# A change to a kernel

A Trainium2 kernel in raw Bass. Each change is traced through the code before it is run; then its result is given, and at the end why.

## The inputs

From the reference program:

~~~python
kernel_name = 'mk_decoder_preln_d1_seqx_r4_2f26c4'
~~~

The reference program's inputs, by name, type and shape:

~~~text
x: float32 [1, 2048, 256]
ctx_1024: float32 [1, 1601, 256]
L0_attn_W_qkv: float32 [256, 768]
L0_attn_b_qkv: float32 [768]
L0_attn_ln_w: float32 [256]
L0_attn_ln_b: float32 [256]
L0_xattn_Wq: float32 [256, 256]
L0_xattn_bq: float32 [256]
L0_xattn_Wk: float32 [256, 256]
L0_xattn_bk: float32 [256]
L0_xattn_Wv: float32 [256, 256]
L0_xattn_bv: float32 [256]
L0_xattn_Wo: float32 [256, 256]
L0_xattn_bo: float32 [256]
L0_ffn_Wq: float32 [256, 256]
L0_ffn_bq: float32 [256]
L0_ffn_Wk: float32 [256, 256]
L0_ffn_bk: float32 [256]
L0_ffn_Wv: float32 [256, 256]
L0_ffn_bv: float32 [256]
L0_ffn_Wo: float32 [256, 256]
L0_ffn_bo: float32 [256]
L0_ffn_router_w: float32 [256, 1]
L0_ffn_router_b: float32 [1]
L0_ffn_W1: float32 [4, 256, 1024]
L0_ffn_b1: float32 [4, 1024]
L0_ffn_W2: float32 [4, 1024, 256]
L0_ffn_b2: float32 [4, 256]
L0_ffn_ln1_g: float32 [256]
L0_ffn_ln1_b: float32 [256]
L0_ffn_ln2_g: float32 [256]
L0_ffn_ln2_b: float32 [256]
~~~

## The kernel

This version passes the check below. Parts that the changes do not touch are left out, as marked.

~~~python
import concourse.bass as bass
from concourse import mybir
from contextlib import ExitStack
def decoder_layer_kernel(nc, io, out):
    fp32, fp16, i32 = mybir.dt.float32, mybir.dt.float16, mybir.dt.int32
    ALU = mybir.AluOpType
    ACT = mybir.ActivationFunctionType
    AX = mybir.AxisListType
    P = 128
    T, C = io["x"].shape[1:]
    S_CTX = io["ctx_1024"].shape[1]
    NT = T // P
    KC = C // P
    GRP = 4
    NG = NT // GRP
    QG = GRP * P
# ... lines 17 to 19 left out
    H, D = 16, C // 16
    SLOT = 64
    MROW = 3 * D
# ... lines 23 to 25 left out
    with ctx:
# ... lines 27 to 32 left out
        k_op = sb("k_op", [P, H // 2, T], fp16)
        v_aug = sb("v_aug", [P, NT, H, 2 * D])
        q_arena = sb("q_arena", [P, NT * H * SLOT // 2])
# ... lines 36 to 42 left out
        ROWS = ["xattn_bq", "xattn_bk", "xattn_bv", "xattn_bo", "ffn_bq", "ffn_bk", "ffn_bv", "ffn_bo",
                "ffn_router_w", "ffn_ln1_g", "ffn_ln1_b", "ffn_ln2_g", "ffn_ln2_b"]
        rows = sb("rows", [P, len(ROWS), C])
        def row(name, n=1):
            i = ROWS.index(name)
            return rows[:, i:i + n, :].rearrange("p n c -> p (n c)")
        ident = sb("ident", [P, P])
        ident16 = sb("ident16", [P, P], fp16)
# ... lines 51 to 55 left out
        E, F = io["L0_ffn_W1"].shape[0], io["L0_ffn_W1"].shape[2]
# ... lines 57 to 70 left out
        q_op = q_arena[:, :].bitcast(fp16).rearrange("p (a t) -> p a t", a=H // 2)
        q_tok = sb("q_tok", [P, 2, H, SLOT], fp16)
# ... lines 73 to 81 left out
        xT = carve(p_arena, 512, 2, KC, P)
        s_pair = [ctx.enter_context(nc.psum_tensor(f"s_pair{i}", [P, 1024], fp32)) for i in range(2)]
        singles = [ctx.enter_context(nc.psum_tensor(f"bank{i}", [P, 512], fp32)) for i in range(4, 8)]
        def bank(i):
            return s_pair[i // 2][:, (i % 2) * 512:(i % 2 + 1) * 512] if i < 4 else singles[i - 4][:, :]
# ... lines 87 to 101 left out
        def tile_at(t, stage, n):
            if isinstance(t, int) and not 0 <= t - stage < n:
                return None
            return t - stage
        def some(t, least=1):
            return not isinstance(t, int) or t >= least
# ... lines 108 to 113 left out
        def norm_apply(dve, i, ring, source, dest, steps, count, roots):
# ... lines 115 to 117 left out
            dve.tensor_scalar(dest, source, mean_var[:, ring, 0:1], rstd[:, ring:ring + 1],
                              ALU.subtract, ALU.mult).then_inc(steps, 1)
        def band_tensor(pe):
# ... lines 121 to 123 left out
            def tick(t, r):
                if (i := tile_at(t, 3, NT)) is not None:
                    pe.wait_ge(s["band_st"], i + 1)
                    if some(i):
                        pe.wait_ge(s["band_out"], 5 * i)
                    q, prev = (r - 3) % 4, (r - 4) % 4
                    pe.matmul(bank(7)[:, 0:C], band_st[:, q % 2, 0:P], band_v[:, q, :], start=True, stop=False)
                    pe.matmul(bank(7)[:, 0:C], band_st[:, q % 2, P:2 * P], band_v[:, prev, :],
                              start=False, stop=True).then_inc(s["band_av"], 1)
                if (i := tile_at(t, 2, NT)) is not None:
                    pe.wait_ge(s["band_qkv"], 2 * i + 2)
                    if some(i):
                        pe.wait_ge(s["band_st"], i)
                    q, prev = (r - 2) % 4, (r - 3) % 4
                    for part, keys in ((0, q), (1, prev)):
                        for k in range(KC):
                            last = pe.matmul(bank(6)[:, part * P:(part + 1) * P], band_qk[:, keys, KC + k, :],
                                             band_qk[:, q, k, :], start=k == 0, stop=k == KC - 1)
                    last.then_inc(s["band_s"], 1)
                if (i := tile_at(t, 1, NT)) is not None:
                    pe.wait_ge(s["band_xT"], i + 1)
                    if some(i - 1):
                        pe.wait_ge(s["band_qkv"], 2 * (i - 1))
                    q = (r - 1) % 2
                    for f in range(4):
                        for k in range(KC):
                            pe.matmul(bank(2 + q)[:, f * P:(f + 1) * P], w_band[:, k, f * P:(f + 1) * P], xT[:, q, k, :],
                                      start=k == 0, stop=k == KC - 1)
                    for k in range(KC):
                        last = pe.matmul(bank(4 + q)[:, 0:C], xT[:, q, k, :], w_band[:, k, 2 * C:3 * C],
                                         start=k == 0, stop=k == KC - 1)
                    last.then_inc(s["band_qkv_ps"], 1)
                if (i := tile_at(t, 0, NT)) is not None:
                    pe.wait_ge(s["band_ln"], 4 * i + 4)
                    if some(i - 1):
                        pe.wait_ge(s["band_xT"], i - 1)
                    q = r % 2
                    for k in range(KC):
                        last = pe.transpose(bank(q)[:, k * P:(k + 1) * P], xin[:, q, k * P:(k + 1) * P], ident[:, :])
                    last.then_inc(s["band_xT_ps"], 1)
            ticks(pe, NT, 3, tick)
        def band_scalar(act):
            act.wait_ge(s["const"], 1)
            def tick(t, r):
                if (i := tile_at(t, 3, NT)) is not None:
                    norm_root(act, 2 + (r - 3) % 2, s["band_out"], 5 * i, s["band_root"])
                if (i := tile_at(t, 0, NT)) is not None:
                    norm_root(act, r % 2, s["band_ln"], 4 * i, s["band_ln_root"])
                    act.wait_ge(s["band_xT_ps"], i + 1)
                    if some(i - 1):
                        act.wait_ge(s["band_qkv_ps"], i - 1)
                    act.activation(xT[:, r % 2, :, :], bank(r % 2)[:, 0:C].rearrange("p (k t) -> p k t", k=KC),
                                   ACT.Copy).then_inc(s["band_xT"], 1)
            ticks(act, NT, 3, tick)
        def band_vector(dve):
# ... lines 179 to 181 left out
            def tick(t, r):
                if isinstance(t, int) and t == GRP - 1:
                    dve.wait_ge(s["ld_x"], 16)
                o = bank(7)[:, 0:C]
# ... lines 186 to 194 left out
                if (i := tile_at(t, 2, NT)) is not None:
                    dve.wait_ge(s["band_s"], i + 1)
                    if some(i - 1):
                        dve.wait_ge(s["band_av"], i - 1)
                    dve.tensor_tensor(band_st[:, (r - 2) % 2, :], bank(6)[:, 0:2 * P], band_mask[:, :],
# ... lines 200 to 204 left out
                if (i := tile_at(t, 3, NT)) is not None:
# ... lines 206 to 213 left out
                    dve.scalar_tensor_tensor(x_sb[:, i, :], band_tmp[:, q3, :], rstd[:, ring:ring + 1], x_sb[:, i, :],
                                             ALU.mult, ALU.add).then_inc(s["band_out"], 1)
                if (i := tile_at(t, 0, NT)) is not None:
                    if some(i - 1):
                        dve.wait_ge(s["band_xT_ps"], i - 1)
                    norm_apply(dve, i, r % 2, x_sb[:, i, :], xin[:, r % 2, :], s["band_ln"], 4 * i, s["band_ln_root"])
                if (i := tile_at(t, 1, NT)) is not None:
                    q = (r - 1) % 4
                    dve.wait_ge(s["band_qkv_ps"], i + 1)
                    dve.tensor_tensor(band_qk[:, q, :, :], bank(2 + q % 2).rearrange("p (f t) -> p f t", f=4),
                                      bqk_col[:, :].unsqueeze(2).broadcast_to([P, 4, P]), ALU.add).then_inc(s["band_qkv"], 1)
                    dve.tensor_tensor(band_v[:, q, :], bank(4 + q % 2)[:, 0:C], band_rows[:, 0, :],
                                      ALU.add).then_inc(s["band_qkv"], 1)
            ticks(dve, NT, 3, tick)
        def band_gpsimd(pool):
            pool.wait_ge(s["ld_band"], 16 * 5)
            def tick(t, r):
                if (i := tile_at(t, 1, NT)) is not None:
                    pool.wait_ge(s["band_ln"], 4 * i + 4)
                    pool.tensor_tensor(x_sb[:, i, :], x_sb[:, i, :], band_rows[:, 2, :], ALU.add).then_inc(s["band_xb"], 1)
            ticks(pool, NT, 1, tick)
        def weights_tensor(pe):
# ... lines 236 to 238 left out
            for w in range(4):
                for k in range(KC):
                    for o in range(KC):
                        last = pe.transpose(bank(w)[:, k * C + o * P:k * C + (o + 1) * P],
                                            w_xraw[:, w, o, k * P:(k + 1) * P], ident[:, :])
                last.then_inc(s["xw_ps"], 1)
        def weights_scalar(act):
            for w, dest in enumerate((w_xq[:, :, :], w_xkv[:, :, 0:C], w_xkv[:, :, C:2 * C], w_xo[:, :, :])):
                act.wait_ge(s["xw_ps"], w + 1)
                act.activation(dest, bank(w).rearrange("p (k n) -> p k n", k=KC), ACT.Copy).then_inc(s["xw"], 1)
        HEAD = 6
        qk32 = carve(p_arena, 1024, 2, 2 * C)
        k_tok = carve(p_arena, 2048, 2, H * SLOT // 2)
        k_tok = k_tok.rearrange("p a b -> p (a b)").bitcast(fp16).rearrange("p (a h s) -> p a h s", h=H, s=SLOT)
        at_in = carve(p_arena, 3072, 2, C)
        aT = carve(p_arena, 3584, 2, KC, P)
        class Stage:
            def __init__(self, name, tiles, weights, width, bias, has_q, has_kv, front=None, loaded=None, beside=False):
                self.name, self.tiles, self.weights, self.width = name, tiles, weights, width
                self.bias, self.has_q, self.has_kv, self.front, self.loaded = bias, has_q, has_kv, front, loaded
                self.f = 1 if front else 0
                self.s = {n: ctx.enter_context(nc.semaphore(f"{name}_{n}")) for n in (
                    "in0", "in1", "ln", "root", "xT_ps", "xT", "proj", "sum", "hi", "split", "copy", "kT", "kop", "qT", "qop",
                    "at", "aT_ps", "aT", "o_ps", "kept", "res", "res_bias")}
                self.xin, self.xT = (at_in, aT) if beside else (xin, xT)
                self.qk = qk32[:, :, C:2 * C] if beside else qk32
                self.xT_bank, self.proj_banks = (0, (1, 5)) if beside else (2, (3, 4))
            def rows(self, t):
                return CTX_LAST if self.loaded and isinstance(t, int) and t == NCT - 1 else P
# ... lines 268 to 294 stand in the diff
                    if some(i - 1):
                        pe.wait_ge(z["split"], i - 1)
                    for at in range(0, st.width, 512):
                        w = min(512, st.width - at)
                        dest = bank(st.proj_banks[q])[0:m, 0:w] if at == 0 else bank(5)[0:m, q * C:q * C + w]
                        for k in range(KC):
                            last = pe.matmul(dest, st.xT[:, q, k, 0:m], st.weights[:, k, at:at + w],
                                             start=k == 0, stop=k == KC - 1)
                    last.then_inc(z["proj"], 1)
                if (i := tile_at(t, f + 1, n)) is not None:
                    q, m = (r - f - 1) % 2, st.rows(i)
                    if st.loaded:
                        pe.wait_ge(z[f"in{q}"], 16 * half(i, r - f - 1) + 16)
                    else:
                        pe.wait_ge(z["ln"], 4 * i + 4)
                    if some(i):
                        pe.wait_ge(z["xT"], i)
                    for k in range(KC):
                        last = pe.transpose(bank(st.xT_bank)[:, k * P:k * P + m], st.xin[0:m, q, k * P:(k + 1) * P], ident[0:m, 0:m])
                    last.then_inc(z["xT_ps"], 1)
                if st.front and (i := tile_at(t, 1, n)) is not None:
                    pe.wait_ge(z["aT"], i + 1)
                    if some(i):
                        pe.wait_ge(z["res"], i)
                    for k in range(KC):
                        last = pe.matmul(bank(1)[:, 0:C], aT[:, (r - 1) % 2, k, :], st.front[:, k, :],
                                         start=k == 0, stop=k == KC - 1)
                    last.then_inc(z["o_ps"], 1)
                if st.front and (i := tile_at(t, 0, n)) is not None:
                    pe.wait_ge(z["at"], i + 1)
                    if some(i):
                        pe.wait_ge(z["aT"], i)
# ... lines 327 to 347 stand in the diff
                    if some(i - 1):
                        act.wait_ge(z["proj"], i - 1)
                    act.activation(st.xT[:, q, :, 0:m], bank(st.xT_bank)[:, 0:C].rearrange("p (k t) -> p k t", k=KC)[:, :, 0:m],
                                   ACT.Copy).then_inc(z["xT"], 1)
                if st.front and (i := tile_at(t, 0, n)) is not None:
                    act.wait_ge(z["aT_ps"], i + 1)
                    if some(i - 1):
                        act.wait_ge(z["o_ps"], i - 1)
                    act.activation(aT[:, r % 2, :, :], bank(0)[:, 0:C].rearrange("p (k t) -> p k t", k=KC),
                                   ACT.Copy).then_inc(z["aT"], 1)
                if (i := tile_at(t, f + 2, n)) is not None:
                    q, m = (r - f - 2) % 2, st.rows(i)
                    act.wait_ge(z["hi"], i + 1)
                    if st.has_q:
                        last = act.activation(q_tok[0:m, q, :, D:2 * D], q_tok[0:m, q, :, 0:D], ACT.Copy)
                    if st.has_kv:
                        last = act.activation(k_tok[0:m, q, :, 2 * D:3 * D], k_tok[0:m, q, :, 0:D], ACT.Copy)
# ... lines 365 to 370 stand in the diff
            ck = C if st.has_q else 0
            first = C * (st.has_q + st.has_kv)
            def tick(t, r):
                i, b = tile_at(t, f + 2, n), None if st.loaded else tile_at(t, f, n)
                if i is not None:
                    q, m = (r - f - 2) % 2, st.rows(i)
                    dve.wait_ge(z["proj"], i + 1)
                    dve.tensor_tensor(st.qk[0:m, q, 0:first], bank(st.proj_banks[q])[0:m, 0:first], row(st.bias, first // C)[0:m, :],
                                      ALU.add).then_inc(z["sum"], 1)
                if st.front and b is not None:
                    dve.wait_ge(z["o_ps"], b + 1)
                    dve.wait_ge(z["res_bias"], b + 1)
                    dve.tensor_tensor(x_sb[:, b, :], bank(1)[:, 0:C], x_sb[:, b, :], ALU.add).then_inc(z["res"], 1)
                    dve.wait_ge(z["res"], b + 1)
                if i is not None and st.has_kv:
                    v_ps = bank(5)[0:m, q * C:(q + 1) * C] if first == 2 * C else bank(st.proj_banks[q])[0:m, C:2 * C]
                    dve.tensor_tensor(v_aug[0:m, i, :, 0:D], v_ps.rearrange("p (h d) -> p h d", h=H),
                                      row(st.bias, 3)[0:m, first:first + C].rearrange("p (h d) -> p h d", h=H)
                                      if st.has_q else row(st.bias, 2)[0:m, C:2 * C].rearrange("p (h d) -> p h d", h=H),
                                      ALU.add)
                if b is not None:
                    dve.bn_stats(stat6[:, (r - f) % 2, :], x_sb[:, b, :]).then_inc(z["ln"], 1)
                    dve.wait_ge(z["ln"], 4 * b + 1)
                if i is not None:
                    dve.wait_ge(z["sum"], i + 1)
                    parts = []
                    if st.has_q:
                        if some(i - 1):
                            dve.wait_ge(z["qT"], i - 1)
                        parts.append((q_tok[0:m, q, :, :], 2 * D, st.qk[0:m, q, 0:C].rearrange("p (h d) -> p h d", h=H)))
                    if st.has_kv:
                        if some(i - 1):
                            dve.wait_ge(z["kT"], i - 1)
                        parts.append((k_tok[0:m, q, :, :], D, st.qk[0:m, q, ck:ck + C].rearrange("p (h d) -> p h d", h=H)))
                    for op, _, full in parts:
                        last = dve.tensor_copy(op[:, :, 0:D], full)
                    last.then_inc(z["hi"], 1)
                    dve.wait_ge(z["hi"], i + 1)
                    for op, lo, full in parts:
                        last = dve.tensor_tensor(op[:, :, lo:lo + D], full, op[:, :, 0:D], ALU.subtract)
                    last.then_inc(z["split"], 1)
                if not st.loaded and (i := tile_at(t, f, n)) is not None:
                    norm_aggr(dve, (r - f) % 2, z["ln"])
                    if some(i - 1):
                        dve.wait_ge(z["xT_ps"], i - 1)
                        if st.front:
                            dve.wait_ge(z["kept"], i - 1)
                    norm_apply(dve, i, (r - f) % 2, x_sb[:, i, :], st.xin[:, (r - f) % 2, :], z["ln"], 4 * i, z["root"])
            return tick
        def stage_gpsimd(pool, st):
            z, f, n = st.s, st.f, st.tiles
            def tick(t, r):
                if st.front and (i := tile_at(t, 0, n)) is not None:
                    if some(i - 1):
                        pool.wait_ge(z["aT_ps"], i - 1)
                    pool.tensor_tensor(x_sb[:, i, :], x_sb[:, i, :], row("xattn_bo"), ALU.add).then_inc(z["res_bias"], 1)
                    pool.tensor_copy(at_in[:, r % 2, :], attn_tok[:, i, :]).then_inc(z["at"], 1)
                if st.front and (i := tile_at(t, f + 1, n)) is not None:
                    pool.wait_ge(z["ln"], 4 * i + 4)
                    pool.tensor_tensor(src_sb[:, i, :], st.xin[:, (r - f - 1) % 2, :], row("ffn_bo"), ALU.add).then_inc(z["kept"], 1)
            ticks(pool, n, f + 3, tick, HEAD, 2)
        def half(i, r):
            return i // 2 if isinstance(i, int) else (i - r % 2) // 2
        def stage_sync(sp, st):
            z, n = st.s, st.tiles
            def tick(t, r):
                m = st.rows(t)
                if some(t - 1):
                    sp.wait_ge(z["xT_ps"], t - 1)
                sp.dma_start(xin[0:m, r % 2, :], st.loaded[bass.ds(t * P, m), :]).then_inc(z[f"in{r % 2}"], 16)
            ticks(sp, n, 0, tick, HEAD, 2)
        ctx_kv = Stage("ctx", NCT, w_xkv, 2 * C, "xattn_bk", has_q=False, has_kv=True, loaded=io["ctx_1024"][0])
        cross_q = Stage("xq", NT, w_xq, C, "xattn_bq", has_q=True, has_kv=False, beside=True)
        self_qkv = Stage("self", NT, w_fqkv, 3 * C, "ffn_bq", has_q=True, has_kv=True, front=w_xo)
# ... lines 445 to 453 left out
        BLOCKS = 4 * NG
        ITEMS = 32
        LEAD = 12
        RESULT_AT = 3
        nm_part = sb("nm_part", [P, 2, GRP, 4, 2])
        nm = sb("nm", [P, 2, GRP, 32], fp16)
        nm_T = sb("nm_T", [P, 2, GRP, 32], fp16)
        o_sb = sb("o_sb", [P, QG])
        rden = sb("rden", [P, GRP * 4])
        prob = carve(p_arena, 0, 8, QG)
        m_tile, score_bank, o_bank = s_pair, [bank(i) for i in range(4, 7)], bank(7)
        class Attention:
            def __init__(self, name, keys):
                self.tiles = [(i, min(P, keys - i * P)) for i in range(-(-keys // P))]
                self.n = len(self.tiles)
                self.width = -(-keys // 4)
# ... lines 470 to 493 stand in the diff
                b, (a, c, qt), slot = n // ITEMS, at.item(n), at.item_slot[n]
                if part == 0 and slot >= 2:
                    pe.wait_ge(z["m_free"], slot - 1)
                rows, pair, at_q = slice(SLOT * (a % 2), SLOT * (a % 2) + MROW), b % 4 * 2 + a // 2, b // 4 * QG + qt * P
                k0 = at.starts[2 * c + part]
                last = pe.matmul(m_tile[slot % 2][:, part * 512:part * 512 + at.width], q_op[rows, pair, at_q:at_q + P],
                                 k_op[rows, pair, k0:k0 + at.width], start=True, stop=True, tile_position=(SLOT * (a % 2), 0))
                if part == 1:
                    last.then_inc(z["m_ready"], 1)
            def score(b, kt, i):
                m, k, a = at.tiles[kt][1], 4 * (at.n * b + kt) + i, at.heads_at(b, kt)[i]
                if kt == 0 and i == 0:
                    pe.wait_ge(z["q_max"], 16 * 16 * (b + 1))
                if k >= 3:
                    pe.wait_ge(z["exp"], k - 2)
                rows, pair = slice(SLOT * (a % 2), SLOT * (a % 2) + MROW + 1), b % 4 * 2 + a // 2
                pe.matmul(score_bank[k % 3][0:m, :], k_op[rows, pair, kt * P:kt * P + m], q_op[rows, pair, b // 4 * QG:(b // 4 + 1) * QG],
                          start=True, stop=True, tile_position=(SLOT * (a % 2), 0)).then_inc(z["score"], 1)
            def sums(b, kt):
                m, unit = at.tiles[kt][1], at.n * b + kt
                pe.wait_ge(z["exp"], 4 * (unit + 1))
                if kt == 0 and b:
                    pe.wait_ge(z["o_sb"], b)
                for i, a in enumerate(at.heads_at(b, kt)):
                    last = pe.matmul(o_bank[32 * a:32 * a + 32, :], v_aug[0:m, kt, b % 4 * 4 + a, :],
                                     prob[0:m, (4 * unit + i) % 8, :], start=kt == 0, stop=kt == at.n - 1, tile_position=(0, 32 * a))
                last.then_inc(z["pv"], 1)
            def turn_sums(b):
                slot = at.result_slot[b]
                pe.wait_ge(z["m_free"], slot - 1)
                pe.wait_ge(z["o_sb"], b + 1)
# ... lines 525 to 549 stand in the diff
        def attention_scalar(act, at):
            z = at.s
            def read_sums(b):
                act.wait_ge(z["pv"], at.n * (b + 1))
                if b:
                    act.wait_ge(z["m_ready"], at.result_slot[b - 1] + 1)
                act.activation(o_sb[:, :], o_bank, ACT.Copy).then_inc(z["o_sb"], 1)
            for b in range(BLOCKS):
                for kt, m in at.tiles:
                    unit = at.n * b + kt
                    for i in range(4):
                        k = 4 * unit + i
                        act.wait_ge(z["score"], k + 1)
                        if i == 0 and unit >= 2:
                            act.wait_ge(z["pv"], unit - 1)
                        act.activation(prob[0:m, k % 8, :], score_bank[k % 3][0:m, :], ACT.Exp, scale=SCALE).then_inc(z["exp"], 1)
                    if kt == 0 and b:
                        read_sums(b - 1)
            read_sums(BLOCKS - 1)
        def attention_vector(dve, at):
            z = at.s
            def maximum(n):
                b, (a, c, qt), slot = n // ITEMS, at.item(n), at.item_slot[n]
                dve.wait_ge(z["m_ready"], slot + 1)
                dve.tensor_reduce(nm_part[:, b % 2, qt, a, c:c + 1],
                                  m_tile[slot % 2][:, :].rearrange("p (h k) -> p h k", h=2)[:, :, 0:at.width],
                                  AX.XY, ALU.max, negate=True).then_inc(z["m_free"], 1)
                if n % ITEMS == ITEMS - 1:
                    dve.wait_ge(z["m_free"], slot + 1)
                    dve.tensor_reduce(nm[:, b % 2, :, 0:4], nm_part[:, b % 2, :, :, :], AX.X, ALU.min).then_inc(z["nm"], 1)
                    dve.wait_ge(z["nm"], b + 1)
                    if b >= 2:
                        dve.wait_ge(z["q_max"], 16 * 16 * (b - 1))
                    dve.transpose(nm_T[:, b % 2, :, :].rearrange("p q r -> p (q r)"),
                                  nm[:, b % 2, :, :].rearrange("p q r -> p (q r)")).then_inc(z["nm_T"], 1)
            def result(b):
                slot = at.result_slot[b]
                turned = m_tile[slot % 2][:, 0:512].rearrange("p (q a d) -> p q a d", q=GRP, a=4)
                by_q = rden[:, :].rearrange("p (q a) -> p q a", a=4)
                dve.wait_ge(z["m_ready"], slot + 1)
                if b:
                    dve.wait_ge(z["m_free"], at.result_slot[b - 1] + 1)
                dve.reciprocal(by_q, turned[:, :, :, D]).then_inc(z["recip"], 1)
                dve.wait_ge(z["recip"], b + 1)
# ... lines 594 to 606 stand in the diff
            z = at.s
            for b in range(BLOCKS):
                sp.wait_ge(z["nm_T"], b + 1)
                for a in range(4):
                    for qt in range(GRP):
                        row, at_q = SLOT * (a % 2) + MROW, b // 4 * QG + qt * P
                        sp.dma_start(q_op[row:row + 1, b % 4 * 2 + a // 2, at_q:at_q + P].rearrange("p (i r) -> p i r", i=4),
                                     nm_T[a:P:32, b % 2, qt, :]).then_inc(z["q_max"], 16)
        cross = Attention("cross", S_CTX)
        selfa = Attention("selfa", T)
        post = sems(*("post_" + n for n in ("at", "aT_ps", "aT", "o_ps", "ln", "root", "norm", "apply", "product", "key")))
        post_sum = band_tmp
        product = xin
        key = carve(p_arena, 1024, NT)
        def post_gpsimd(pool):
            pool.wait_ge(selfa.s["m_free"], selfa.slots)
            def tick(t, r):
                if (i := tile_at(t, 0, NT)) is not None:
                    if some(i - 1):
                        pool.wait_ge(post["post_aT_ps"], i - 1)
                    pool.tensor_copy(at_in[:, r % 2, :], attn_tok[:, i, :]).then_inc(post["post_at"], 1)
                if (i := tile_at(t, 3, NT)) is not None:
                    pool.wait_ge(post["post_norm"], i + 1)
                    if some(i - 1):
# ... lines 631 to 633 left out
        def post_tensor(pe):
            z = post
            def tick(t, r):
                if (i := tile_at(t, 1, NT)) is not None:
                    pe.wait_ge(z["post_aT"], i + 1)
                    if some(i - 1):
                        pe.wait_ge(z["post_ln"], 3 * (i - 1) - 2)
                    for k in range(KC):
                        last = pe.matmul(bank(1 + (r - 1) % 2)[:, 0:C], aT[:, (r - 1) % 2, k, :], w_fo[:, k, :], start=k == 0, stop=k == KC - 1)
                    last.then_inc(z["post_o_ps"], 1)
                if (i := tile_at(t, 0, NT)) is not None:
                    pe.wait_ge(z["post_at"], i + 1)
                    if some(i):
                        pe.wait_ge(z["post_aT"], i)
                    for k in range(KC):
                        last = pe.transpose(bank(0)[:, k * P:(k + 1) * P], at_in[:, r % 2, k * P:(k + 1) * P], ident[:, :])
                    last.then_inc(z["post_aT_ps"], 1)
            ticks(pe, NT, 2, tick, HEAD, 2)
        def post_scalar(act):
            z = post
            def tick(t, r):
                if (i := tile_at(t, 0, NT)) is not None:
                    act.wait_ge(z["post_aT_ps"], i + 1)
                    if some(i - 1):
                        act.wait_ge(z["post_o_ps"], i - 1)
                    act.activation(aT[:, r % 2, :, :], bank(0)[:, 0:C].rearrange("p (k t) -> p k t", k=KC),
                                   ACT.Copy).then_inc(z["post_aT"], 1)
                if (i := tile_at(t, 4, NT)) is not None:
                    act.wait_ge(z["post_product"], i + 1)
                    act.activation(product[:, (r - 4) % 2, :], product[:, (r - 4) % 2, :], ACT.Copy,
                                   accum_out=key[:, bass.ds(i, 1)]).then_inc(z["post_key"], 1)
# ... lines 665 to 669 left out
        def post_vector(dve):
            z = post
            def tick(t, r):
                i, b = tile_at(t, 1, NT), tile_at(t, 2, NT)
                q, p = (r - 1) % 2, (r - 2) % 2
                if i is not None:
                    if some(i - 1):
                        dve.wait_ge(z["post_norm"], i - 1)
                    dve.wait_ge(z["post_o_ps"], i + 1)
                    dve.tensor_tensor(post_sum[:, q, :], bank(1 + q)[:, 0:C], src_sb[:, i, :], ALU.add).then_inc(z["post_ln"], 1)
# ... lines 680 to 687 left out
                if b is not None:
# ... lines 689 to 691 left out
                    dve.scalar_tensor_tensor(src_sb[:, b, :], post_sum[:, p, :], rstd[:, p:p + 1], row("ffn_ln1_b"),
                                             ALU.mult, ALU.add).then_inc(z["post_norm"], 1)
# ... lines 694 to 698 left out
        moe = sems(*("moe_" + n for n in ("weights", "consts", "const_f", "route", "rank_ps", "count_ps", "token_ps",
                                          "rows_stored", "in0", "in1", "res0", "res1", "xT_ps", "xT", "w1", "w2", "b1", "h_ps", "relu",
                                          "y_ps", "kept", "apply", "stored0", "stored1", "ln", "root", "xb")))
# ... lines 702 to 704 left out
        w1_sb = k_op[:, :, :].rearrange("p a b -> p (a b)").bitcast(fp32)
# ... lines 706 to 716 left out
        before_token, ones = (band_mask[:, i * P // 2:(i + 1) * P // 2].bitcast(fp16) for i in range(2))
# ... lines 718 to 726 left out
        chosen = small(E * NT // 2).bitcast(fp16).rearrange("p (e t) -> p e t", t=NT)
        place = small(E, NT)
        counts, full, first = small(E), small(E, NT), small(E)
        tiles_of, place_f = small(E), small(NT)
        after, slot_f = small(NS, E), small(NS)
        slot_expert = small(NS).bitcast(i32)
        dest, place_in, place_tile = (small(NT).bitcast(i32) for _ in range(3))
        place_in_f, place_tile_f = small(NT), small(NT)
        in_tile, of_token = small(NT, NS), small(NT * NS // 2).bitcast(fp16).rearrange("p (t s) -> p t s", s=NS)
        in_row = carve(p_arena, 2560, NT * P // 2).bitcast(fp16).rearrange("p (t r) -> p t r", r=P)
# ... lines 737 to 741 left out
        place_ps, count_ps, token_ps = bank(5)[:, 0:E * NT], bank(6)[:, 0:E * NT], bank(7)[:, 0:NS]
        def by_tile(rows):
            return rows.rearrange("(t p) c -> p t c", p=P)
# ... lines 745 to 760 left out
        def moe_constants(pool):
# ... lines 762 to 769 left out
            pool.wait_ge(self_qkv.s["ln"], 4 * NT)
            pool.tensor_tensor(x_sb[:, :, :], x_sb[:, :, :], row("ffn_ln2_b").unsqueeze(1).broadcast_to([P, NT, C]),
                               ALU.add).then_inc(moe["moe_xb"], 1)
        def moe_gpsimd(pool):
# ... lines 774 to 776 left out
            for t in range(NS + 4):
                if t < NS:
# ... lines 779 to 781 left out
                    pool.indirect_dma_start(out=xs_in[:, t % 2, :], out_offset=None, in_=x_rows,
                                            in_offset=bass.IndirectOffsetOnAxis(ap=gather_row[:, t:t + 1], axis=0)
                                            ).then_inc(z[f"moe_in{t % 2}"], 16)
                if 0 <= (i := t - 3) < NS:
                    if i >= 2:
                        pool.wait_ge(z["moe_apply"], 3 * (i - 1))
                    pool.indirect_dma_start(out=res_in[:, i % 2, :], out_offset=None, in_=res_rows,
                                            in_offset=bass.IndirectOffsetOnAxis(ap=gather_row[:, i:i + 1], axis=0)
                                            ).then_inc(z[f"moe_res{i % 2}"], 16)
                if 0 <= (i := t - 4) < NS:
                    pool.wait_ge(z["moe_apply"], 3 * i + 3)
                    pool.indirect_dma_start(out=out[0], in_=y_out[:, i % 2, :], in_offset=None,
                                            out_offset=bass.IndirectOffsetOnAxis(ap=scatter_row[:, i:i + 1], axis=0),
                                            bounds_check=T - 1, oob_is_err=False).then_inc(z[f"moe_stored{i % 2}"], 16)
        def moe_tensor(pe):
# ... lines 797 to 810 left out
            def tick(t, r):
                if (i := tile_at(t, 2, NS)) is not None:
# ... lines 813 to 815 left out
                    if some(i - 1):
                        pe.wait_ge(z["moe_relu"], FC * (i - 1))
                    for c in range(FC):
                        for k in range(KC):
                            last = pe.matmul(bank(2 * q + c // 4)[:, (c % 4) * P:(c % 4 + 1) * P], w1_use[:, k, c * P:(c + 1) * P],
                                             xsT[:, q, k, :], start=k == 0, stop=k == KC - 1)
                        last.then_inc(z["moe_h_ps"], 1)
                if (i := tile_at(t, 1, NS)) is not None:
                    q = (r - 1) % 2
                    pe.wait_ge(z[f"moe_in{q}"], 16 * half(i, r - 1) + 16)
                    if some(i - 1):
                        pe.wait_ge(z["moe_xT"], i - 1)
                    for k in range(KC):
                        last = pe.transpose(bank(4 + 3 * q)[:, k * P:(k + 1) * P], xs_in[:, q, k * P:(k + 1) * P], ident[:, :])
# ... lines 830 to 840 left out
        def moe_scalar(act):
# ... lines 842 to 845 left out
            def tick(t, r):
# ... lines 847 to 856 left out
                if (i := tile_at(t, 1, NS)) is not None:
                    act.activation(w1_use.rearrange("p k f -> p (k f)"), w1_sb[:, bass.ds(e * WIDE, WIDE)], ACT.Copy).then_inc(z["moe_w1"], 1)
                    if some(i):
                        act.wait_ge(z["moe_relu"], FC * i)
                    act.activation(b1_use[:, :], b1_col[:, :, :].rearrange("p e c -> p (e c)")[:, bass.ds(e * FC, FC)],
                                   ACT.Copy).then_inc(z["moe_b1"], 1)
# ... lines 863 to 868 left out
        def moe_vector(dve):
# ... lines 870 to 873 left out
            dve.memset(first[:, 0:1], 0.0).then_inc(z["moe_const_f"], 1)
# ... lines 875 to 879 left out
            dve.tensor_scalar(key, key, router_bias[:, :], None, ALU.add).then_inc(z["moe_route"], 1)
# ... lines 881 to 897 left out
            dve.tensor_reduce(counts, count_ps.rearrange(by_expert, t=NT), AX.X, ALU.add).then_inc(z["moe_route"], 1)
# ... lines 899 to 901 left out
            dve.tensor_reduce(tiles_of, full, AX.X, ALU.add).then_inc(z["moe_route"], 1)
            for e in range(1, E):
                dve.wait_ge(z["moe_route"], 11 + e)
                dve.tensor_tensor(first[:, e:e + 1], first[:, e - 1:e], tiles_of[:, e - 1:e], ALU.add).then_inc(z["moe_route"], 1)
            dve.wait_ge(z["moe_route"], 11 + E)
            dve.wait_ge(z["moe_rank_ps"], 1)
            dve.scalar_tensor_tensor(place, spread(first, NT), float(P), place_ps.rearrange(by_expert, t=NT),
                                     ALU.mult, ALU.add).then_inc(z["moe_route"], 1)
# ... lines 910 to 912 left out
            dve.tensor_reduce(place_f, place.rearrange("p e t -> p t e"), AX.X, ALU.add).then_inc(z["moe_route"], 1)
            dve.wait_ge(z["moe_route"], 14 + E)
            dve.tensor_copy(dest, place_f).then_inc(z["moe_route"], 1)
            dve.wait_ge(z["moe_route"], 15 + E)
            dve.tensor_scalar(place_in, dest, P - 1, None, ALU.bitwise_and).then_inc(z["moe_route"], 1)
            dve.tensor_scalar(place_tile, dest, P.bit_length() - 1, None, ALU.logical_shift_right).then_inc(z["moe_route"], 1)
# ... lines 919 to 928 left out
            dve.tensor_tensor(after, spread(ids_f[:, 0:NS], E), along(first, NS), ALU.is_ge).then_inc(z["moe_route"], 1)
            dve.wait_ge(z["moe_route"], 23 + E)
            dve.tensor_reduce(slot_f, after[:, :, 1:E], AX.X, ALU.add).then_inc(z["moe_route"], 1)
# ... lines 932 to 936 left out
            dve.tensor_tensor(token_f, token_ps, empty, ALU.add).then_inc(z["moe_route"], 1)
            dve.wait_ge(z["moe_route"], 27 + E)
            dve.tensor_scalar(gather_f, token_f, -1.0, float(T - 1), ALU.add, ALU.min).then_inc(z["moe_route"], 1)
            dve.tensor_scalar(token_f, token_f, -1.0, None, ALU.add).then_inc(z["moe_route"], 1)
# ... lines 941 to 946 left out
            def tick(t, r):
# ... lines 948 to 951 left out
                if (i := tile_at(t, 1, NS)) is not None:
                    dve.wait_ge(z["moe_xT_ps"], i + 1)
                    dve.tensor_copy(xsT[:, (r - 1) % 2, :, :], bank(4 + 3 * ((r - 1) % 2))[:, 0:C].rearrange("p (k t) -> p k t", k=KC)).then_inc(z["moe_xT"], 1)
                if (i := tile_at(t, 4, NS)) is not None:
# ... lines 956 to 961 left out
                    dve.wait_ge(z[f"moe_res{q}"], 16 * half(i, r) + 16)
                    dve.scalar_tensor_tensor(y_out[:, q, :], y_out[:, q, :], rstd[:, q:q + 1], res_in[:, q, :],
                                             ALU.mult, ALU.add).then_inc(z["moe_apply"], 1)
                if (i := tile_at(t, 3, NS)) is not None:
# ... lines 966 to 968 left out
                    if some(i - 1):
                        dve.wait_ge(z[f"moe_stored{q}"], 16 * half(i - 2, r - 3) + 16)
                    dve.tensor_tensor(y_out[:, q, :], bank(5 + q)[:, 0:C], x_kept[:, q, :], ALU.add).then_inc(z["moe_ln"], 1)
# ... lines 972 to 974 left out
                if (b := tile_at(t, 1, NS)) is not None:
                    dve.tensor_tensor(x_kept[:, (r - 1) % 2, :], xs_in[:, (r - 1) % 2, :], b2_rows[:, bass.ds(expert_of[1] * C, C)],
                                      ALU.add).then_inc(z["moe_kept"], 1)
                if i is not None:
                    dve.bn_aggr(mean_var[:, q, :], stat6[:, q, :]).then_inc(z["moe_ln"], 1)
                if (i := tile_at(t, 2, NS)) is not None:
                    dve.tensor_copy(w2_use.rearrange("p c n -> p (c n)"), w2_sb[:, bass.ds(expert_of[2] * WIDE, WIDE)]).then_inc(z["moe_w2"], 1)
# ... lines 982 to 1011 left out
        def _(pool):
            pool.memset(eps_col[:, :], EPS).then_inc(s["const"], 1)
            pool.memset(ident[:, :], 0.0).then_inc(s["const_zero"], 1)
            pool.memset(ident16[:, :], 0.0).then_inc(s["const_zero"], 1)
# ... lines 1016 to 1028 left out
            for q in range(2):
                pool.memset(k_tok[:, q, :, MROW:SLOT], 0.0).then_inc(s["k_const"], 1)
            pool.wait_ge(s["k_const"], 2)
            for q in range(2):
                pool.memset(k_tok[:, q, :, MROW:MROW + 1], 1.0).then_inc(s["k_const"], 1)
            pool.memset(q_tok[:, :, :, MROW:SLOT], 0.0).then_inc(s["q_const"], 1)
# ... lines 1035 to 1037 left out
            for q in range(2):
                pool.memset(k_tok[:, q, :, MROW:SLOT], 0.0).then_inc(s["k_const"], 1)
            pool.wait_ge(s["k_const"], 6)
            for q in range(2):
                pool.memset(k_tok[:, q, :, MROW:MROW + 1], 1.0).then_inc(s["k_const"], 1)
# ... lines 1043 to 1047 left out
        def _(pe):
# ... lines 1049 to 1056 left out
            pe.wait_ge(cross_q.s["qop"], NT)
            pe.wait_ge(s["v_const"], 2)
            pe.wait_ge(ctx_kv.s["kop"], NCT)
# ... lines 1060 to 1064 left out
            pe.wait_ge(self_qkv.s["kop"], NT)
            pe.wait_ge(self_qkv.s["qop"], NT)
# ... lines 1067 to 1113 left out
~~~

## The check

Each version is built for the chip and then run in the instruction-level simulator with its race detector on. The run must end, and the outputs must be finite and agree with the reference within bounds. A version can fail by a data race, a semaphore race, a deadlock, NaN or inf, wrong values, a read of memory that it has not written, or a refusal by the build. The simulator fills memory that was never written with NaN and refuses most reads of bytes that still belong to an earlier tile.

## Change 1, to the kernel above

~~~diff
--- before.py
+++ after.py
@@ -268,27 +268,6 @@
         def stage_tensor(pe, st):
             z, f, n = st.s, st.f, st.tiles
             def tick(t, r):
-                if st.has_kv and (i := tile_at(t, f + 3, n)) is not None:
-                    q, m = (r - f - 3) % 2, st.rows(i)
-                    pe.wait_ge(z["split"], i + 1)
-                    pe.wait_ge(z["copy"], i + 1)
-                    if some(i):
-                        pe.wait_ge(z["kop"], i)
-                    for pair in range(H // 2):
-                        last = pe.transpose(bank(6).bitcast(fp16)[:, pair * P:pair * P + m],
-                                            k_tok[0:m, q, 2 * pair:2 * pair + 2, :].rearrange("p h s -> p (h s)"),
-                                            ident16[0:m, 0:m])
-                    last.then_inc(z["kT"], 1)
-                if st.has_q and (i := tile_at(t, f + 3, n)) is not None:
-                    q = (r - f - 3) % 2
-                    pe.wait_ge(z["split"], i + 1)
-                    pe.wait_ge(z["copy"], i + 1)
-                    if some(i):
-                        pe.wait_ge(z["qop"], i)
-                    for pair in range(H // 2):
-                        last = pe.transpose(bank(7).bitcast(fp16)[:, pair * P:(pair + 1) * P],
-                                            q_tok[:, q, 2 * pair:2 * pair + 2, :].rearrange("p h s -> p (h s)"), ident16[:, :])
-                    last.then_inc(z["qT"], 1)
                 if (i := tile_at(t, f + 2, n)) is not None:
                     q, m = (r - f - 2) % 2, st.rows(i)
                     pe.wait_ge(z["xT"], i + 1)
@@ -327,21 +306,31 @@
                     for k in range(KC):
                         last = pe.transpose(bank(0)[:, k * P:(k + 1) * P], at_in[:, r % 2, k * P:(k + 1) * P], ident[:, :])
                     last.then_inc(z["aT_ps"], 1)
+                if st.has_kv and (i := tile_at(t, f + 3, n)) is not None:
+                    q, m = (r - f - 3) % 2, st.rows(i)
+                    pe.wait_ge(z["split"], i + 1)
+                    pe.wait_ge(z["copy"], i + 1)
+                    if some(i):
+                        pe.wait_ge(z["kop"], i)
+                    for pair in range(H // 2):
+                        last = pe.transpose(bank(6).bitcast(fp16)[:, pair * P:pair * P + m],
+                                            k_tok[0:m, q, 2 * pair:2 * pair + 2, :].rearrange("p h s -> p (h s)"),
+                                            ident16[0:m, 0:m])
+                    last.then_inc(z["kT"], 1)
+                if st.has_q and (i := tile_at(t, f + 3, n)) is not None:
+                    q = (r - f - 3) % 2
+                    pe.wait_ge(z["split"], i + 1)
+                    pe.wait_ge(z["copy"], i + 1)
+                    if some(i):
+                        pe.wait_ge(z["qop"], i)
+                    for pair in range(H // 2):
+                        last = pe.transpose(bank(7).bitcast(fp16)[:, pair * P:(pair + 1) * P],
+                                            q_tok[:, q, 2 * pair:2 * pair + 2, :].rearrange("p h s -> p (h s)"), ident16[:, :])
+                    last.then_inc(z["qT"], 1)
             return tick
         def stage_scalar(act, st):
             z, f, n = st.s, st.f, st.tiles
             def tick(t, r):
-                if st.has_kv and (i := tile_at(t, f + 3, n)) is not None:
-                    m = st.rows(i)
-                    act.wait_ge(z["kT"], i + 1)
-                    act.activation(k_op[:, :, bass.ds(i * P, m)],
-                                   bank(6).bitcast(fp16).rearrange("p (h t) -> p h t", t=P)[:, :, 0:m],
-                                   ACT.Copy).then_inc(z["kop"], 1)
-                if st.has_q and (i := tile_at(t, f + 3, n)) is not None:
-                    act.wait_ge(z["qT"], i + 1)
-                    act.activation(q_op[:, :, bass.ds(i * P, P)],
-                                   bank(7).bitcast(fp16).rearrange("p (h t) -> p h t", t=P),
-                                   ACT.Copy).then_inc(z["qop"], 1)
                 if (i := tile_at(t, f + 1, n)) is not None:
                     q, m = (r - f - 1) % 2, st.rows(i)
                     act.wait_ge(z["xT_ps"], i + 1)
@@ -365,6 +354,17 @@
                     last.then_inc(z["copy"], 1)
                 if not st.loaded and (i := tile_at(t, f, n)) is not None:
                     norm_root(act, (r - f) % 2, z["ln"], 4 * i, z["root"])
+                if st.has_kv and (i := tile_at(t, f + 3, n)) is not None:
+                    m = st.rows(i)
+                    act.wait_ge(z["kT"], i + 1)
+                    act.activation(k_op[:, :, bass.ds(i * P, m)],
+                                   bank(6).bitcast(fp16).rearrange("p (h t) -> p h t", t=P)[:, :, 0:m],
+                                   ACT.Copy).then_inc(z["kop"], 1)
+                if st.has_q and (i := tile_at(t, f + 3, n)) is not None:
+                    act.wait_ge(z["qT"], i + 1)
+                    act.activation(q_op[:, :, bass.ds(i * P, P)],
+                                   bank(7).bitcast(fp16).rearrange("p (h t) -> p h t", t=P),
+                                   ACT.Copy).then_inc(z["qop"], 1)
             return tick
         def stage_vector(dve, st):
             z, f, n = st.s, st.f, st.tiles
@@ -470,24 +470,32 @@
                 self.starts = [min(i * self.width, keys - self.width) for i in range(4)]
                 self.s = {n: ctx.enter_context(nc.semaphore(f"{name}_{n}")) for n in (
                     "m_ready", "m_free", "nm", "nm_T", "q_max", "score", "exp", "pv", "o_sb", "recip")}
-                self.item_slot, self.result_slot, at = {n: n for n in range(ITEMS)}, {}, ITEMS
+                self.item_slot, self.result_slot, at = {n: n for n in range(ITEMS + LEAD)}, {}, ITEMS + LEAD
                 for b in range(BLOCKS):
                     for kt in range(self.n):
                         for n in self.items_at(b, kt):
                             self.item_slot[n], at = at, at + 1
-                        if kt == RESULT_AT and b:
+                        if self.result_after(b, kt):
                             self.result_slot[b - 1], at = at, at + 1
                 self.result_slot[BLOCKS - 1] = at
                 self.slots = at + 1
+            def parts_at(self, b, kt):
+                low, high = (min(2 * (ITEMS + LEAD) + 2 * ITEMS * (self.n * b + k) // self.n, 2 * ITEMS * BLOCKS) for k in (kt, kt + 1))
+                return range(low, high)
             def items_at(self, b, kt):
-                low, high = (ITEMS * (b + 1) + (LEAD if b else 0), ITEMS * (b + 2) + LEAD)
-                low, high = min(low, ITEMS * BLOCKS), min(high, ITEMS * BLOCKS)
-                return range(low + (high - low) * kt // self.n, low + (high - low) * (kt + 1) // self.n)
+                parts = self.parts_at(b, kt)
+                return range(parts.start // 2, parts.stop // 2)
+            def result_after(self, b, kt):
+                whole = [k for k in range(RESULT_AT, self.n) if self.parts_at(b, k).stop % 2 == 0]
+                return b > 0 and kt == whole[0]
             def item(self, n):
                 return (1, 0, 3, 2)[n % 4], n // 4 % 2, n % ITEMS // 8
             def heads_at(self, b, kt):
-                first = self.items_at(b, kt)
-                return (1, 3, 0, 2) if first and self.item(first[0])[0] % 2 == 0 else (0, 2, 1, 3)
+                halves = [self.item(p // 2)[0] % 2 for p in self.parts_at(b, kt)][:4]
+                if sorted(halves) != [0, 0, 1, 1]:
+                    halves = [1, 1, 0, 0]
+                free = {0: [0, 2], 1: [1, 3]}
+                return tuple(free[1 - h].pop(0) for h in halves)
         def attention_tensor(pe, at):
             z = at.s
             def maximum(n, part):
@@ -525,25 +533,22 @@
                 for q in range(GRP):
                     last = pe.transpose(m_tile[slot % 2][:, q * P:(q + 1) * P], o_sb[:, q * P:(q + 1) * P], ident[:, :])
                 last.then_inc(z["m_ready"], 1)
-            for n in range(ITEMS):
-                maximum(n, 0)
-                maximum(n, 1)
+            for part in range(2 * (ITEMS + LEAD)):
+                maximum(part // 2, part % 2)
             for b in range(BLOCKS):
                 for kt in range(at.n):
-                    items = at.items_at(b, kt)
-                    for half in range(2):
-                        for i in range(2):
-                            score(b, kt, 2 * half + i)
-                            if half < len(items):
-                                maximum(items[half], i)
+                    parts = at.parts_at(b, kt)
+                    for i in range(4):
+                        score(b, kt, i)
+                        if i < len(parts):
+                            maximum(parts[i] // 2, parts[i] % 2)
                     if kt:
                         sums(b, kt - 1)
                     elif b:
                         sums(b - 1, at.n - 1)
-                    for n in items[2:]:
-                        maximum(n, 0)
-                        maximum(n, 1)
-                    if kt == RESULT_AT and b:
+                    for part in parts[4:]:
+                        maximum(part // 2, part % 2)
+                    if at.result_after(b, kt):
                         turn_sums(b - 1)
             sums(BLOCKS - 1, at.n - 1)
             turn_sums(BLOCKS - 1)
@@ -594,13 +599,13 @@
                 dve.tensor_tensor(attn_tok[:, b // 4 * GRP:(b // 4 + 1) * GRP, b % 4 * 4 * D:(b % 4 + 1) * 4 * D]
                                   .rearrange("p q (a d) -> p q a d", a=4),
                                   turned[:, :, :, 0:D], by_q.unsqueeze(3).broadcast_to([P, GRP, 4, D]), ALU.mult).then_inc(z["m_free"], 1)
-            for n in range(ITEMS):
+            for n in range(ITEMS + LEAD):
                 maximum(n)
             for b in range(BLOCKS):
                 for kt in range(at.n):
                     for n in at.items_at(b, kt):
                         maximum(n)
-                    if kt == RESULT_AT and b:
+                    if at.result_after(b, kt):
                         result(b - 1)
             result(BLOCKS - 1)
         def attention_sync(sp, at):
~~~

### Trace

1. The hunks, in order.
 - Hunk 1 (`stage_tensor`): takes the f+3 transposes (k_tok → bank 6, `kT`; q_tok → bank 7, `qT`) from the head of the tick. Their waits on `split`, `copy`, `kop`, `qop` go with them.
 - Hunk 2: puts them at the tail of the PE tick and takes the k_op/q_op copies from the head of the ACT tick.
 - Hunk 3: puts those copies at the tail of the ACT tick.
 - Hunk 4 (`Attention`): prologue of ITEMS + LEAD = 44 items; new `parts_at`, `items_at`, `result_after`, `heads_at`; touches `item_slot` and `result_slot`.
 - Hunk 5 (`attention_tensor`): issues half items ("parts") into m_tile, one after each score.
 - Hunk 6 (`attention_vector`): 44 prologue maxima, and `result_after` in place of `kt == RESULT_AT and b`.

2. Does the reorder make a wait cycle? Take self_qkv, f = 1, tick t = 10. PE runs projection tile 7, xT transpose tile 8, front tile 9, at tile 10, then k/q transposes tile 6. Projection 7 needs `xT` 8, from ACT tick 9. The tile 6 transposes need `split` 7 and `copy` 7, from DVE and ACT tick 9, and `kop` 6, from the tail of ACT tick 9. That ACT tail needs `kT` 6 from PE tick 9. DVE tile 7 needs `qT` and `kT` ≥ 6, that is tiles 0 to 5, from PE tick 9. ACT's copy of tile 7 needs `hi` 8 from DVE tick 10, which needs `proj` 8 and `o_ps` 10 from PE tick 10, both before the PE tail. Every edge points backwards, so there is no cycle.

3. Are the operand buffers still guarded? k_tok[q] and q_tok[q] are rewritten after `dve.wait_ge(z["kT"], i - 1)` and its `qT` twin. Bank 6 is rewritten after `kop` i and bank 7 after `qop` i. st.qk[q] of tile i is written after `proj` i+1, and PE reached that projection only after `split` i-1, so the tile i-2 readers are done. xT[q] is guarded by `proj` i-1. These close on explicit waits.

4. What did the removed head wait order besides its own transposes? Before, PE at tick t met `pe.wait_ge(z["split"], i + 1)` for tile t-f-3 ahead of the projection of tile t-f-2. Projection i therefore ran only after `split` ≥ i, meaning DVE had finished tile i-1. Now the projection has only the following guards: `pe.wait_ge(z["xT"], i + 1)` and `pe.wait_ge(z["split"], i - 1)`, so DVE is known to be finished only through tile i-2.

5. Does any bank serve both parities? xin and x_sb show C = 2P through band bank use (`bank(2 + q)` as 4 P-wide pieces holds 2C). For self, width is 3C = 768, so the second trip of `for at in range(0, st.width, 512)` writes `bank(5)[0:m, q * C:q * C + w]`: columns 0–255 for even tiles and 256–511 for odd ones, of one 2 KiB bank. DVE reads `v_ps = bank(5)[0:m, q * C:(q + 1) * C]`. With i = 7, PE writes columns 256–511 while DVE may read columns 0–255 for tile 6, on the same four quadrants.

6. Is that pair ordered some other way? DVE reads v of tile 6 in tick 9, after `o_ps` 9 and its `res`, and before `split` 7. PE's waits before projection 7 are: tick 9 tail `split` 6, `copy` 6, `kop` 5, `qop` 5; tick 9 front `res` 8 (a DVE tick 8 increment); tick 9 xT transpose `ln` 32, end of DVE tick 8; and tick 10 `xT` 8. ACT gives `xT` 8 at the head of its tick 9, after its tick 8 root, which needs only DVE tick 8 `ln`. None carries DVE tick 9's v read. The `proj` 7 that DVE waits for orders tile 6's write before its read, not the read before tile 7's write. The pair is unordered on every middle tick. The first case is i = 1: no `split` wait applies there (`some(i - 1)` is false), and tile 0's read is open.

7. Does a bank shared on disjoint columns matter? The Trainium skill, on the PSUM page, states that a TensorE write and a VectorE read in one bank and quadrant at once collide even on disjoint columns, and gives the rule to guard by bank and quadrant with a semaphore. By bytes alone there is no overlap. The relu lines of `moe_scalar`, which could show whether per-column sharing passes elsewhere, are left out.

8. Other banks under the same loss: ctx uses banks 3 and 4 by parity with width 512, cross_q banks 1 and 5 by parity with width 256; neither shares a bank across tiles. Bank 2 (xT) is guarded by `xT` i, bank 1 by `res`, bank 0 by `aT`. Only self's bank 5 is exposed.

9. Attention indices. With n = 13, `parts_at(0, 0)` = 88..91 and items 44 and 45; prologue slots 0..43 meet `at` = 44. With n = 16 there are 4 parts, 2 items. At the end of block b, parts reach 88 + 64(b+1), beyond the 64(b+2) needed for block b+1's maxima, so `q_max` at `score(b+1, 0, 0)` can be met. The last trips are capped at 64·BLOCKS and give empty ranges.

10. Could an item be split by a result slot? `result_after` accepts only an even `stop`, and kt = n-1 is always even (88 + 64(b+1), or the cap), so `whole[0]` exists whenever n ≥ 4. PE's `turn_sums`, DVE's `result` and the slot table use the same predicate after the same items, so `m_free` and `m_ready` counts agree.

11. `heads_at`: item 44 has a = 1 and item 45 a = 0, so halves are 1, 1, 0, 0 and the heads are (0, 2, 1, 3). Any four consecutive parts hold two of each half; a shorter list takes the default. `score` and `sums` call the same method, so prob slots match v heads. Scores go to banks 4–6 and maxima to banks 0–3, so a score and a maximum on different row tiles do not meet in a bank.

12. nm_part and nm_T keep their `b % 2` buffering with `q_max` 256(b-1). In the 44-item prologue, item 31 finishes block 0 and items 32–43 go to nm_part[1]. `turn_sums` still follows `o_sb` and `read_sums` follows `m_ready`. This closes.

13. Weighing: the attention rewrite traces clean, and the stage reorder keeps every byte hazard guarded. The one fault found is bank 5 in self_qkv: projection i writes one half while DVE's v read of tile i-1 of the other half is unordered, because the `split` ≥ i wait moved behind it. The forecast is a PSUM bank conflict there. The doubt is whether the check counts disjoint columns of a bank without actual time overlap.

Verdict before the run: it fails with a data race (chance of passing: 42 in 100).

### Result

The version failed with a data race.

~~~text
PsumBankConflict: PSUM bank conflict (core 0): DVE READ(bank5) and the earlier PE WRITE(bank5) both use PSUM bank 5, partitions 0-31, and nothing orders them: the earlier instruction is PE instruction #3430 and engine DVE is only synchronized with PE instructions through #3424.
Prior Instruction I-6336 :  PE Matmult out=[dt.float32@bank5_set+256:[[512, 128], [1, 256]]] in=[dt.float32@w_fqkv_set+1280:[[1536, 128], [1, 256]], dt.float32@p_arena_set+896:[[4096, 128], [1, 128]]] start_tensor_calc=False stop_tensor_calc=True tile_size=(128, 128) tile_position=(0, 0)  update:S[self_proj]++1
Current Instruction I-19160 : DVE TensorTensor wait:S[self_res]>=3 out=[dt.float32@v_aug_set:[[8192, 128], [32, 16], [1, 16]]] in=[dt.float32@bank5_set:[[512, 128], [1, 256]], dt.float32@rows_set+1536:[[3328, 128], [1, 256]]] op=AluOpType.add 
~~~

## Trying a fix

Step 6 found this fault, including its opening case. `bank5_set+256` in PE #3430 is tile 1's second projection trip; DVE's read under `self_res` >= 3 is tile 0's v. DVE's #3424 bound covers only `o_ps` 3. That trip must wait for `split` i.

~~~diff
--- before.py
+++ after.py
@@ -276,4 +276,6 @@
                     for at in range(0, st.width, 512):
                         w = min(512, st.width - at)
+                        if at and some(i):
+                            pe.wait_ge(z["split"], i)
                         dest = bank(st.proj_banks[q])[0:m, 0:w] if at == 0 else bank(5)[0:m, q * C:q * C + w]
                         for k in range(KC):
~~~

`split` i follows DVE's v read of tile i-1, so both halves of bank 5 become ordered; only the self stage has a second trip. DVE reaches `split` i with PE increments from earlier ticks, so no cycle arises, and `split` i+1 still needs `proj` i+1, after the wait. The moved transposes stay at the tail. The remaining risk is a later fault in self attention, whose 16-tile indices trace clean. Chance of passing: 89 in 100.

The patched version passed the check.

The run confirms that waiting for `split` i before the second trip closes the fault, and that the self attention runs too; the patched version was not run on a chip. The wait adds more order than needed: `hi` i already follows the v read. In `self_qkv`, PE's second trip also waits for DVE's subtractions of tile i-1, as the whole projection did before change 1. "covers only `o_ps` 3" is too narrow: earlier PE work, such as `proj` 1, is covered too.

## Why change 1 failed

The rule, in the message and on the Trainium skill's PSUM page alike, is per bank and quadrant, not per byte. In the passing kernel the transposes' `pe.wait_ge(z["split"], i + 1)` stood ahead of the projection and protected these lines. The page records this pairing colliding on trn2 even on disjoint columns, so a chip could raise `PSUM_COLLISION` and read wrong data when the accesses overlap.

The trace in hindsight. Steps 4 to 7 decided it, and they hold: the lost `split` wait, the bank shared by parity, the missing order, and the bank and quadrant rule. Step 6's list of PE's waits leaves out some, such as `aT` 9 and `at` 10 of tick 9, which do not carry DVE tick 9's v read either. Step 3's "so the tile i-2 readers are done" agrees with the code and does not cover tile i-1's read of bank 5. Step 8's "Only self's bank 5 is exposed" is borne out by the printed waits for the stage banks. Its "neither shares a bank across tiles" holds only for neighbouring tiles: tiles i and i-2 share one, guarded by `split` i-1.

The first result settles step 13's doubt: the checker counts two engines' accesses to disjoint columns of a bank in the same quadrant, one of them a write, as a conflict when nothing orders them. Of the attention in steps 9 to 12, the cross attention comes before `self_qkv`, whose front reads `attn_tok`, and it drew no message. The failing run did not reach the self attention. The patched version leaves those lines as they are and passed with both.

To carry over. When a block of waits is moved behind other work on the same engine, list what each wait also ordered for the instructions it used to precede, and test PSUM by bank and quadrant, so that column halves of one bank in the same quadrant, one read by one engine and the other written by another, still need an order between the two accesses.
